# A change to a kernel

A Trainium2 kernel in Tile for eight cores. Each change is traced through the code before it is run; then its result is given, and at the end why.

## The inputs

From the reference program:

~~~python
kernel_name = 'mk_recurrent_d1_jaxref_r4_88aa77'
~~~

The reference program's inputs, by name, type and shape, before any split over the cores:

~~~text
L0_attn_x_bld: bfloat16 [4, 1024, 256]
L0_attn_Wq: bfloat16 [256, 16, 64]
L0_attn_Wkv_down: bfloat16 [256, 64]
L0_attn_Wk_up: bfloat16 [64, 16, 64]
L0_attn_Wv_up: bfloat16 [64, 16, 64]
L0_attn_Wout: bfloat16 [16, 64, 256]
L0_ffn_wqkv: bfloat16 [2, 256, 1536]
L0_ffn_q_scale: bfloat16 [2, 64]
L0_ffn_k_scale: bfloat16 [2, 64]
L0_ffn_wo: bfloat16 [2, 512, 256]
L0_ffn_ln_g: bfloat16 [2, 256]
L0_ffn_ln_b: bfloat16 [2, 256]
L0_ffn_w1: bfloat16 [2, 256, 1364]
L0_ffn_b1: bfloat16 [2, 1364]
L0_ffn_w2: bfloat16 [2, 682, 256]
L0_ffn_b2: bfloat16 [2, 256]
~~~

## The kernel

This version passes the check below. Parts that the changes do not touch are left out, as marked.

~~~python
import contextlib
import numpy as np
import ml_dtypes
import concourse.bass as bass
import concourse.tile as tile
from concourse import mybir
BF = mybir.dt.bfloat16
F32 = mybir.dt.float32
AF = mybir.ActivationFunctionType
ALU = mybir.AluOpType
AX = mybir.AxisListType
PSUM = bass.MemoryType.PSUM
G8 = [list(range(8))]
# ... lines 14 to 21 left out
def _tables():
    p = np.arange(640) - 128.0
    half = np.arange(0, 64, 2, dtype=np.float64)
    inv = 1.0 / 10000.0 ** (half / 64)
    fr = p[:, None] * inv[None]
    base = (half + 0.4 * 64) / (1.4 * 64)
    sc = base[None] ** ((p - 192.0) / 64.0)[:, None]
    c, s = np.cos(fr), np.sin(fr)
    def pack(cq, ck):
        t = np.stack([cq, ck], 1)
        return t.reshape(5, 128, 128).transpose(1, 0, 2).copy()
    C = pack(8 * np.concatenate([c * sc, c * sc], -1), np.concatenate([c / sc, c / sc], -1))
    S = pack(8 * np.concatenate([-s * sc, s * sc], -1), np.concatenate([-s / sc, s / sc], -1))
# ... lines 35 to 41 stand in the diff
        self.eng = {}
        self.slots = {k: [0.0] * n for k, n in slots.items()}
        self.events = {}
        self.tasks = []
        self.session = False
        self.names, self.log = [], []
    def add(self, gen, prio, t=0.0):
        k = [gen, prio, t, None, len(self.names), 0, None]
        self.names.append(gen.__name__)
        self.log.append([])
        self.tasks.append(k)
        k[3] = next(gen)
    def start_of(self, k):
        r = k[3]
        t = 0.0
        for e in r["need"]:
# ... lines 58 to 60 left out
        for tag, n in r["al"].items():
# ... lines 62 to 67 left out
        t0 = {e: max(t, k[2] + (0.05 if e == k[6] else 0.2), self.eng.get(e, 0.0)) for e, _ in r["eng"]}
        return min((t0[e] + c, t0[e], c, e) for e, c in r["eng"])[1:]
    def rank(self, k):
        r = RANK[k[4]] if self.ranked else []
        return r[k[5]] - k[1] if k[5] < len(r) else -k[1]
    def run(self):
        while self.tasks:
# ... lines 75 to 79 left out
            _, (t, cost, eng), k = best
            r = k[3]
            self.log[k[4]].append(r)
            k[5] += 1
            for tag, n in r["al"].items():
# ... lines 85 to 89 left out
            try:
                k[3] = k[0].send(eng)
            except StopIteration:
                self.tasks.remove(k)
            self.eng[eng] = end
            k[2] = end
            k[6] = eng
            for tag, n in r["fr"].items():
                self.slots[tag] += [end + 0.2] * n
            for e, d in r["ev"].items():
# ... lines 100 to 102 left out
def St(eng, cost, need=(), al=None, fr=None, ev=None, ex=False, gl=None):
    engs = [(eng, cost)] if isinstance(eng, str) else list(zip(eng, cost))
    return dict(eng=engs, need=need, al=al or {}, fr=fr or {}, ev=ev or {}, ex=ex, gl=gl)
def kernel(tc, ins, outs):
    nc = tc.nc
    pe, dve, act, pool, sp = nc.tensor, nc.vector, nc.scalar, nc.gpsimd, nc.sync
# ... lines 109 to 120 left out
    half_d = nc.inline_tensor(np.repeat((np.arange(8) % 2).astype(np.float32)[:, None], 128, 1), "c_half")
    def program(safe, badi):
        es = contextlib.ExitStack()
        with es:
            P = es.enter_context(tc.tile_pool(name=f"persist{int(safe)}", bufs=1))
            W = es.enter_context(tc.tile_pool(name=f"work{int(safe)}", bufs=2))
            W1 = es.enter_context(tc.tile_pool(name=f"work1{int(safe)}", bufs=1))
            W3 = es.enter_context(tc.tile_pool(name=f"work3{int(safe)}", bufs=3))
            W6 = es.enter_context(tc.tile_pool(name=f"work6{int(safe)}", bufs=6))
            W4 = es.enter_context(tc.tile_pool(name=f"work4{int(safe)}", bufs=4))
# ... lines 131 to 133 left out
            EXPSET = "natural_log_exp_and_others"
            NOSYNC = mybir.DependencyInfo(mybir.DependencyClass.NoSync, mybir.DependencyReason.DATA)
            actst = {"pre": act.preload_act_table_set(EXPSET), "seg": []}
            def nosync(frm, to):
                if not (safe or MANUAL):
                    tc.add_manual_dep(frm.ins, to.ins.name, NOSYNC, reason="act tables")
# ... lines 140 to 147 left out
            def mmtile(shape, dt=F32):
                return PMM.tile(shape, dt, name="mm", tag="mm")
            xin = ins["L0_attn_x_bld"]
            x_own = P.tile([128, 4, 256], BF, name="x_own")
# ... lines 152 to 154 left out
            ident = P.tile([128, 128], BF, name="ident")
# ... lines 156 to 162 left out
            w2 = [P.tile([128, 6, 256], BF, name=f"w2{l}") for l in range(2)]
# ... lines 164 to 199 left out
            sp.dma_start(out=vz[0:4, 0:682], in_=ins["L0_ffn_b1"].rearrange("l (a n) -> (l a) n", a=2))
            sp.dma_start(out=vz[4:6, 0:256], in_=ins["L0_ffn_b2"][:, :])
            sp.dma_start(out=vz[6:8, 0:256], in_=ins["L0_ffn_ln_g"][:, :])
            sp.dma_start(out=vz[8:10, 0:256], in_=ins["L0_ffn_ln_b"][:, :])
# ... lines 204 to 206 left out
            ones1 = P.tile([128, 128], BF, name="ones1")
            dve.memset(ones1[:], 1.0)
# ... lines 209 to 223 left out
            def rview(t, size, i, n):
                return t[:, i:i + 2 * (size + 1)].rearrange("p (c n) -> p c n", c=2)[:, :, :n]
# ... lines 226 to 229 left out
            def ln_rstd(g):
                sl = slice(4 * g, 4 * g + 4)
                rsqrt_act(rst[:, sl], mv[:, sl, 1], lnt[:, sl], bias=epst[:])
            def ln_apply(g, xs):
                for n in range(4):
                    m = 4 * g + n
                    dve.tensor_scalar(xn[:, m, :], xs[:, n, :], mv[:, m, 0:1], rst[:, m:m + 1], op0=ALU.subtract, op1=ALU.mult)
            def ln_T(g, c):
                pt = mmtile([128, 4, 128], BF)
                for k in range(4):
                    pe.transpose(pt[:, k, :], xn[:, 4 * g + k, c * 128:(c + 1) * 128], ident[:])
                return pt[:].rearrange("p a b -> p (a b)")
            own_cols = [Hs[0][:, 128:640], Hs[0][:, HS + 129:HS + 641]]
            ln_stats(0, x_own)
            ln_rstd(0)
            ln_apply(0, x_own)
            for c, f in ((0, act.copy), (1, dve.tensor_copy)):
                f(own_cols[c], ln_T(0, c))
            def a_own():
                for c in range(2):
                    yield St("DVE", 0.25, ev={f"xw{c}": 0})
                    dve.tensor_copy(xpad[:, c, bass.ds(half * 512 + 129, 512)], own_cols[c])
            def a_oth():
                yield St("DVE", 1.9)
# ... lines 254 to 256 left out
                yield St("DVE", 1.1)
                ln_apply(1, x_oth)
                for c in range(2):
                    yield St("PE", 0.45, al={"mm": 1})
                    pt = ln_T(1, c)
                    who = yield St(("ACT", "DVE"), (0.5, 0.35), fr={"mm": 1}, ev={f"xo{c}": 0.3})
                    dst = xpad[:, c, bass.ds((1 - half) * 512 + 129, 512)]
                    (act.copy if who == "ACT" else dve.tensor_copy)(dst, pt)
                yield St("DVE", 0.4, ev={"h0": 0}, need=["xo0", "xo1"])
                v = xpad[:, 0, bass.ds((1 - half) * 512 + 129 + 384, 128)]
                dve.tensor_scalar(Hs[0][:, 0:128], v, hv[:, 0:1], None, op0=ALU.mult)
                v = xpad[:, 1, bass.ds((1 - half) * 512 + 129 + 383, 129)]
                dve.tensor_scalar(Hs[0][:, HS:HS + 129], v, hv[:, 0:1], None, op0=ALU.mult)
            TC = [P.tile([128, 5, 2, 64], BF, name=f"TC{l}") for l in range(2)]
            TS = [P.tile([128, 5, 2, 64], BF, name=f"TS{l}") for l in range(2)]
            def b_tab(l):
                c4 = tcb.rearrange("p w (a d) -> p w a d", a=2)
                s5 = tsb.rearrange("p w (a d) -> p w a d", a=2)
                for w in (4, 3, 2, 1, 0):
                    yield St("Pool", 0.8, ev={f"tab{l}{w}": 0})
                    pool.tensor_tensor(TC[l][:, w], c4[:, w], qk_s[l][:], op=ALU.mult)
                    q5 = qk_s[l][:].rearrange("p a (e d) -> p a e d", e=2)
                    pool.tensor_tensor(
                        TS[l][:, w].rearrange("p a (e d) -> p a e d", e=2),
                        s5[:, w].rearrange("p a (e d) -> p a e d", e=2),
                        q5[:, :, ::-1, :], op=ALU.mult)
            cB = [P.tile([128, 1], F32, name=f"cB{l}") for l in range(2)]
            def shift_from_sq(dst, b2, mul):
                pool.tensor_scalar(dst, b2, 1e-12, None, op0=ALU.max)
                eact(dst, dst, AF.Ln)
                eact(dst, dst, AF.Exp, scale=0.5)
                pool.tensor_scalar(dst, dst, -mul, 78.0, op0=ALU.mult, op1=ALU.add)
                pool.tensor_scalar(dst, dst, 0.0, None, op0=ALU.min)
            def b_cb(l):
                yield St("DVE", 0.5)
                s2 = W1.tile([128, 2, 64], F32, name="s2", tag="s2")
                dve.tensor_tensor(s2[:], qk_s[l][:], qk_s[l][:], op=ALU.mult)
                pm = W1.tile([128, 2, 32], F32, name="pm", tag="pm")
                dve.tensor_tensor(pm[:], s2[:, :, 0:32], s2[:, :, 32:64], op=ALU.max)
                pr2 = W1.tile([128, 32], F32, name="pr2", tag="pr2")
                dve.tensor_tensor(pr2[:], pm[:, 0, :], pm[:, 1, :], op=ALU.mult)
                b2 = W.tile([128, 1], F32, name="b2", tag="b2")
                dve.reduce_max(b2[:], pr2[:], axis=AX.X)
                yield St("ACT", 0.8, ex=True, ev={f"cB{l}": 0.6})
                shift_from_sq(cB[l][:], b2[:], 8.2)
            cols = P.tile([128, 6, 16], F32, name="cols")
            NST = 256
            stats = P.tile([128, NST], F32, name="stats")
            scount = [0]
            def stat_slot(n):
# ... lines 307 to 310 left out
            if safe:
                dve.tensor_scalar(hneg[:], hv[:], 1.0, 1e30, op0=ALU.subtract, op1=ALU.mult)
# ... lines 313 to 327 left out
            yTs = [P.tile([128, 4, 512], BF, name=f"yT{Q}", tag=f"yT{Q}") for Q in range(2)]
            MM = {"mm": 1}
            AD = ("ACT", "DVE")
            def cpy(who, o, i):
                (act.copy if who == "ACT" else dve.tensor_copy)(o, i)
            def a_lat():
                yield St("Pool", 0.6, need=["xo0", "xo1", "xw0", "xw1"])
# ... lines 335 to 337 left out
                pool.tensor_copy(wdd[:], wd[:, :, None, :].to_broadcast([128, 2, 2, 64]))
                for Q in range(2):
                    yield St("PE", 0.5, al=MM)
                    ps = mmtile([128, 512])
                    for c in range(2):
                        pe.matmul(ps[:], wdd[:, c].rearrange("p a d -> p (a d)"), xpad[:, c, 129 + 512 * Q:129 + 512 * (Q + 1)], start=(c == 0), stop=(c == 1))
                    who = yield St(AD, (0.5, 0.6), fr=MM, ev={f"latT{Q}": 0})
                    cpy(who, latT[:, 512 * Q:512 * (Q + 1)], ps[:])
                yield St("Pool", 2.1)
                pool.tensor_tensor(lsq[:], latT[:], latT[:], op=ALU.mult)
                for Q in range(2):
                    yield St("PE", 0.3, al=MM)
                    ps = mmtile([128, 512])
                    pe.matmul(ps[:], ones1[:], lsq[:, 512 * Q:512 * (Q + 1)], start=True, stop=True)
                    yield St("DVE", 0.6, fr=MM)
                    dve.reduce_max(lm2[:, Q:Q + 1], ps[:], axis=AX.X)
                yield St("DVE", 0.1, ev={"lm": 0})
                dve.tensor_tensor(lm[:], lm2[:, 0:1], lm2[:, 1:2], op=ALU.max)
            def a_lat2():
                yield St("PE", 0.8, al=MM, need=["latT0"])
                ps = mmtile([128, 8, 64])
# ... lines 359 to 361 left out
                who = yield St(AD, (0.5, 0.6), fr=MM, ev={"lat": 0})
                cpy(who, lat[:, :, 0:64], ps[:])
            def a_wp():
                for src, BD, ev in ((wk_sb, BDk, "bdk"), (wv_sb, BDv, "bdv")):
                    yield St("PE", 0.3, al=MM, need=["latT0"])
                    pt = mmtile([128, 4, 64], BF)
                    for j in range(4):
                        pe.transpose(pt[:, j, :], src[:, j * 128:(j + 1) * 128], ident[0:64, 0:64])
                    yield St("ACT", 0.6, fr=MM, ev={ev: 0})
                    act.copy(BD[0:64, :, 0:64], pt[0:64, :, :])
                    act.copy(BD[64:128, :, 64:128], pt[64:128, :, :])
                for j2 in range(2):
                    yield St("PE", 0.5, al=MM)
                    pt = mmtile([128, 2, 2, 128], BF)
                    for jj in range(2):
                        for c in range(2):
                            pe.transpose(pt[:, jj, c, :], wq_sb[:, c, (2 * j2 + jj) * 128:(2 * j2 + jj + 1) * 128], ident[:])
                    who = yield St(AD, (0.5, 0.35), fr=MM)
                    cpy(who, WqT[:, 2 * j2:2 * j2 + 2, :].rearrange("p j d -> p (j d)"), pt[:].rearrange("p j c d -> p (j c d)"))
                for c in range(2):
                    yield St("PE", 0.3, al=MM)
                    ps = mmtile([128, 4, 128])
# ... lines 384 to 441 left out
            def a_v():
                av = None
                for i, (Q, j, R, si) in enumerate(steps):
                    G = 2 * Q + R
                    diag = si == G
                    yield St("PE", 0.37, need=[f"ax{i}"], al={"av": 1} if si == 0 else None, fr={"pa": 1}, ev={f"un{Q}{j}{R}": 0} if diag else None)
# ... lines 448 to 461 left out
                    yield St("DVE", 0.6, fr={"av": 1}, al=None if R else {"yn": 1}, ev={f"yn{Q}{j}": 0} if R else None)
                    if R == 0:
                        yns[Q, j] = W.tile([128, 4, 128], BF, name="yn", tag="yn")
# ... lines 465 to 469 left out
                    dve.tensor_tensor(yn[:, 2 * R:2 * R + 2, :].rearrange("p q (e d) -> p e q d", e=2), av[:, :, :, 0:64],
                                      rv[:, :, :, None].to_broadcast([128, 2, 2, 64]), op=ALU.mult)
            def softmax_rows(sS, n, pieces):
                mx = W.tile([128, pieces], F32, name="mx", tag="mx")
                v = sS[:, 0:n].rearrange("p (a b) -> p a b", a=pieces)
                dve.reduce_max(mx[:], v, axis=AX.X)
                dve.tensor_tensor(v, v, mx[:, :, None].to_broadcast([128, pieces, n // pieces]), op=ALU.subtract)
                pS = W1.tile([128, 1024], BF, name="pS", tag="pS")
                eact(pS[:, 0:n], sS[:, 0:n], AF.Exp)
                pt = mmtile([128, 8, 128], BF)
                for k in range(n // 128):
                    pe.transpose(pt[:, k, :], pS[:, 128 * k:128 * (k + 1)], ident[:])
                pT = W1.tile([128, 8, 128], BF, name="pT", tag="pT")
                dve.tensor_copy(pT[:, 0:n // 128, :], pt[:, 0:n // 128, :])
                return pT
            def a_safe():
                for Q in range(2):
                    for j in range(4):
                        yield St("PE", 20.0, need=[f"cA{Q}", "lat"], al={"mm": 1, "st": 2, "av": 1, "yn": 1}, fr={"mm": 1, "st": 2, "av": 1}, ex=True, ev={f"yn{Q}{j}": 0})
                        yn = yns[Q, j] = W.tile([128, 4, 128], BF, name="yn", tag="yn")
                        for R in range(2):
                            av = PAV.tile([128, 2, 2, 65], F32, name="av", tag="av")
                            for e in range(2):
                                sl = slice(64 * e, 64 * e + 64)
                                for qt in range(2):
                                    T = 4 * Q + 2 * R + qt
                                    n = 128 * (T + 1)
                                    sp_ = PST.tile([128, 1024], F32, name="st", tag="st")
                                    for c0 in range(0, n, 512):
                                        c1 = min(n, c0 + 512)
                                        pe.matmul(sp_[:, c0:c1], qps[Q][sl, j, 256 * R + 128 * qt:256 * R + 128 * qt + 128], latT[sl, c0:c1], start=True, stop=True)
                                    sS = W1.tile([128, 1024], F32, name="sS", tag="sS")
# ... lines 502 to 510 left out
                            dve.tensor_tensor(yn[:, 2 * R:2 * R + 2, :].rearrange("p q (e d) -> p e q d", e=2), av[:, :, :, 0:64],
                                              rv[:, :, :, None].to_broadcast([128, 2, 2, 64]), op=ALU.mult)
            def a_y(Q):
                for j in range(4):
                    yield St("PE", 0.45, al=MM, fr={"yn": 1}, need=[f"yn{Q}{j}"])
                    pt = mmtile([128, 4, 128], BF)
                    for qt in range(4):
                        pe.transpose(pt[:, qt, :], yns[Q, j][:, qt, :], ident[:])
                    who = yield St(AD, (0.5, 0.35), fr=MM, ev={f"y{Q}{j}": 0})
                    cpy(who, yTs[Q][:, j, :], pt[:].rearrange("p a b -> p (a b)"))
            def a_out(Q):
                for c in range(2):
                    yield St("PE", 0.9, al=MM, need=[f"y{Q}{j}" for j in range(4)] + ["wo20", "wo21"])
                    ps = mmtile([128, 512])
                    for j in range(4):
                        pe.matmul(ps[:], Wo2[:, j, c * 128:(c + 1) * 128], yTs[Q][:, j, :], start=(j == 0), stop=(j == 3))
                    who = yield St(AD, (0.5, 0.6), fr=MM, ev={f"s{Q}{c}": 0})
# ... lines 528 to 541 stand in the diff
                    dve.tensor_tensor(s_own[:, cs], s_all[:, bass.ds(half, 1), cs].rearrange("p a b -> p (a b)"), s_rcv[c][:, bass.ds(partner, 1), :].rearrange("p a b -> p (a b)"), op=ALU.add)
            s_own = P.tile([128, 1024], F32, name="s_own")
            def bcast(dst, src):
                with tc.collective(replica_groups=G8, shared_outs=[dst[:]], sems=1) as cc:
                    (recv,) = cc.sems
                    inc = cc.remote_dma_broadcast_einops(dst[:], src[:], remote_sem=recv, repeat="R p f -> S p R f")
                    cc.wait_inc(recv, inc if isinstance(inc, int) else 16, acquire=[dst[:]])
            KT = [[P.tile([128, 4, 128], BF, name=f"kT{w}") for w in range(5)]] * 2
            VA = [[P.tile([128, 8, 65], BF, name=f"va{w}") for w in range(5)]] * 2
            for l in range(1):
                for w in range(5):
                    if w == 0:
                        pool.tensor_copy(VA[l][w][:, :, 64], hv[:].to_broadcast([128, 8]))
                    else:
                        pool.memset(VA[l][w][:, :, 64:65], 1.0)
# ... lines 557 to 563 stand in the diff
                    return [] if w > 1 else ["h0"]
                return {4: ["y1_1"], 3: ["y1_1", "y1_0"], 2: ["y1_0"], 1: ["y1_0", "halo"], 0: ["halo"]}[w]
            def b_projmm(l, w, a):
                hv_ = hview(Hs[l], HS, 128 * w, 128)
                ps = mmtile([128, 512])
                for c in range(2):
                    pe.matmul(ps[:], hv_[:, c, :], wqkv[l][:, c, a * 512:(a + 1) * 512], start=(c == 0), stop=(c == 1))
                return ps
            def b_v(l, w):
                yield St("PE", 0.6, al=MM, need=b_need(l, w))
                ps = b_projmm(l, w, 2)
                who = yield St(AD, (0.5, 0.6), fr=MM, ev={f"v{l}{w}": 0})
                cpy(who, VA[l][w][:, :, 0:64], ps[:].rearrange("p (h d) -> p h d", d=64))
            def b_qk(l, w):
                aa = (0, 1) if w else (1,)
                na = len(aa)
                yield St("PE", 0.6 * na, al={"mm": na, "bq": 1}, need=b_need(l, w))
# ... lines 581 to 588 left out
                for a in aa:
                    who = yield St(("Pool", "ACT"), (1.1, 0.55))
# ... lines 591 to 593 left out
                    else:
                        pool.tensor_tensor(sq[a][:], qb[a][:], qb[a][:], op=ALU.mult)
                for a in aa:
                    yield St("DVE", 0.6)
                    dve.reduce_sum(n2[:, a, :], sq[a][:].rearrange("p (h d) -> p h d", d=64), axis=AX.X)
# ... lines 599 to 601 left out
                eact(nn, nn, AF.Ln, scale=float(2.0 ** 24))
                eact(rv, nn, AF.Exp, scale=-0.5, bias=k24[:])
                for a in aa:
                    yield St("DVE", 1.3, need=[f"tab{l}{w}"])
                    qr = W3.tile([128, 8, 64], BF, name="qr", tag="qr")
                    dve.tensor_tensor(qr[:], qb[a][:].rearrange("p (h d) -> p h d", d=64), rr[:, a, :, None].to_broadcast([128, 8, 64]), op=ALU.mult)
                    qc = W3.tile([128, 512], BF, name="qc", tag="qc")
                    qs = W3.tile([128, 512], BF, name="qs", tag="qs")
                    dve.tensor_tensor(qc[:].rearrange("p (h d) -> p h d", d=64), qr[:], TC[l][:, w, a, None, :].to_broadcast([128, 8, 64]), op=ALU.mult)
                    dve.tensor_tensor(qs[:].rearrange("p (h e d) -> p h e d", e=2, d=32),
                                      qr[:].rearrange("p h (e d) -> p h e d", e=2)[:, :, ::-1, :],
                                      TS[l][:, w, a, None, :].rearrange("p h (e d) -> p h e d", e=2).to_broadcast([128, 8, 2, 32]), op=ALU.mult)
                    yield St("PE", 0.6, al={"mm": 1, "qT": 1} if a == 0 else MM, fr={"bq": 1} if a == aa[-1] else None)
                    pt = mmtile([128, 4, 128])
                    for j in range(4):
                        pe.matmul(pt[:, j, :], qc[:, j * 128:(j + 1) * 128], ident[:], start=True, stop=False)
                        pe.matmul(pt[:, j, :], qs[:, j * 128:(j + 1) * 128], ident[:], start=False, stop=True)
                    who = yield St(AD, (0.5, 0.6), fr=MM, ev={f"{'qk'[a]}{l}{w}": 0})
                    if a == 0:
                        QTs[l, w] = W3.tile([128, 4, 128], BF, name="qT", tag="qT")
                        cpy(who, QTs[l, w][:], pt[:])
                    else:
                        cpy(who, KT[l][w][:], pt[:])
            def b_attn(l, w):
                yield St("PE", 0.4, al={"st": 1, "pa": 2, "at": 1}, need=[f"k{l}{w}", f"k{l}{w - 1}", f"q{l}{w}", f"v{l}{w}", f"v{l}{w - 1}"])
# ... lines 627 to 630 left out
                on = W.tile([128, 4, 2, 64], BF, name="on", tag="on")
                sls = [slice(0, 64), slice(64, 128)]
                def sc(b):
                    st2[b] = PST.tile([128, 2, 4, 128], F32, name="st", tag="st")
                    if b:
                        for m in range(2):
                            for e in range(2):
                                pe.matmul(st2[b][:, e], msk_t[sls[e], m, :], msk_t[sls[e], 2 + m, None, :].to_broadcast([64, 4, 128]), start=(m == 0), stop=False, skip_group_check=True)
# ... lines 639 to 641 left out
                def ex(b):
                    p2 = W6.tile([128, 2, 4, 128], BF, name="pa", tag="pa")
                    eact(p2[:], st2[b][:], AF.Exp, bias=cB[l][:])
# ... lines 645 to 648 left out
                def pv(e):
                    av = mmtile([128, 4, 65])
                    avs.append(av)
# ... lines 652 to 654 left out
                def nrm(e):
# ... lines 656 to 659 left out
                    dve.tensor_tensor(on[:, :, e, :], av[:, :, 0:64], rc[:, :, None].to_broadcast([128, 4, 64]), op=ALU.mult)
                def soft():
                    sc(0)
                    yield St("ACT", 1.0, ex=True, fr={"st": 1}, need=[f"cB{l}"])
                    ex(0)
                    yield St("PE", 0.6, al={"st": 1}, fr={"qT": 1})
# ... lines 666 to 668 left out
                    yield St("PE", 0.3, al=MM)
                    pv(0)
                    yield St("DVE", 0.6, fr=MM)
                    nrm(0)
                    yield St("PE", 0.3, al=MM, fr={"pa": 2})
                    pv(1)
                    yield St("DVE", 0.6, fr=MM)
                    nrm(1)
                def exact():
                    yield St("PE", 10.0, ex=True, fr={"st": 1, "pa": 2, "qT": 1}, al={"mm": 2})
                    for e in range(2):
# ... lines 680 to 683 left out
                        sS = W1.tile([128, 1024], F32, name="sS", tag="sS")
# ... lines 685 to 688 left out
                        if w == 1:
                            dve.tensor_scalar(v[:, :, 0], v[:, :, 0], hneg[:, 0:1], None, op0=ALU.add)
                        pT = softmax_rows(sS, 1024, 4)
                        av = mmtile([128, 4, 65])
                        avs.append(av)
# ... lines 694 to 697 left out
                    yield St("DVE", 0.1, fr={"mm": 2})
                yield from (exact() if safe else soft())
                yield St("PE", 0.45, al=MM)
                pt = mmtile([128, 4, 128], BF)
                for j in range(4):
                    pe.transpose(pt[:, j, :], on[:, j].rearrange("p e d -> p (e d)"), ident[:])
                who = yield St(AD, (0.5, 0.35), fr=MM)
                oT = W.tile([128, 4, 128], BF, name="oT", tag="oT")
                cpy(who, oT[:], pt[:])
                yield St("PE", 0.6, al=MM, fr={"at": 1})
                ps = mmtile([128, 2, 128])
                for c in range(2):
                    for j in range(4):
                        pe.matmul(ps[:, c, :], wo[l][:, j, c * 128:(c + 1) * 128], oT[:, j, :], start=(j == 0), stop=(j == 3))
                yield St("DVE", 0.35, fr=MM, ev={f"x2{l}{w}": 0})
                p0 = 128 * (w - 1)
                dve.tensor_tensor(rview(H2[l], H2S, p0, 128), ps[:], rview(Hs[l], HS, 128 * w, 128), op=ALU.add)
            def b_ffn(l, g):
                p0, n = 256 * g, 256
                hh = hview(H2[l], H2S, p0, n)
                yield St("PE", 0.25, al=MM, need=[f"x2{l}{w}" for w in ((4, 3, 2) if g else (2, 1))] + ([] if g else [f"col{l}"]))
                ps = mmtile([128, n])
# ... lines 720 to 725 stand in the diff
                dve.tensor_tensor(sq[:], hc[:], hc[:], op=ALU.mult)
                yield St("PE", 0.25, al=MM)
                ps = mmtile([128, n])
                for c in range(2):
                    pe.matmul(ps[:], onesm[:], sq[:, c, :], start=(c == 0), stop=(c == 1))
                yield St("ACT", 0.8, ex=True, fr=MM)
                ve = W.tile([128, n], F32, name="ve", tag="ve")
                rs = W.tile([128, n], BF, name="rs", tag="rs")
                rsqrt_act(rs[:], ps[:], ve[:], bias=epst[:])
                yield St("DVE", 0.9)
                hn = W.tile([128, 2, n], BF, name="hn", tag="hn")
                dve.tensor_tensor(hn[:], hc[:], rs[:, None, :].to_broadcast([128, 2, n]), op=ALU.mult)
                for c in range(2):
                    dve.tensor_scalar(hn[:, c, :], hn[:, c, :], cols[:, c, 6 + l:7 + l], cols[:, c, 8 + l:9 + l], op0=ALU.mult, op1=ALU.add)
                hT = W.tile([128, 6, n], BF, name="hT", tag="hT")
                pss = {}
                def mm1(i):
                    ps = pss[i] = mmtile([128, 2, n])
# ... lines 744 to 746 left out
                gels = []
                ges = {}
                def gelu(i):
                    ge = ges[i] = W3.tile([128, n], BF, name="ge", tag="ge")
                    r = act.activation(ge[:], pss[i][:, 1, :], AF.Gelu, bias=cols[:, i, 2 * l + 1:2 * l + 2])
                    if i == 0:
                        for q in actst["seg"]:
                            nosync(r, q)
                        actst["seg"] = []
                    else:
                        nosync(r, gels[0])
                    gels.append(r)
                yield St("PE", 1.0, al={"mm": 2}, need=[])
                mm1(0)
                mm1(1)
                for i in range(6):
                    last = i == 5
                    lastg = l == 1 and g == 0
                    fin = last and lastg
                    yield St("ACT", 0.65, gl="begin" if i == 0 else ("end" if last and not fin else None), fr=MM if i >= 4 else None,
                             need=["yn13"] if lastg and i == 0 else [], ev={"gopen": 0} if lastg and i == 0 else None)
                    gelu(i)
                    actst["gels"] = gels
                    if last:
                        if not fin:
                            pre = act.preload_act_table_set(EXPSET)
                            for q in gels:
                                nosync(pre, q)
                            actst["pre"] = pre
# ... lines 776 to 781 stand in the diff
                    for i in range(6):
                        pe.matmul(ps[:, c, :], w2[l][:, i, c * 128:(c + 1) * 128], hT[:, i, :], start=(i == 0), stop=(i == 5))
                yield St("DVE", 0.8, fr=MM, ev={f"y{l + 1}_{g}": 0})
                res = rview(H2[l], H2S, p0, n)
                if l == 0:
                    dst = rview(Hs[1], HS, 128 + p0, n)
                else:
                    if not gts:
                        gts.append(P.tile([128, 2, 512], F32, name="gT", tag="xsb"))
                    dst = gts[0][:, :, p0:p0 + n]
                for c in range(2):
                    dve.scalar_tensor_tensor(dst[:, c, :], ps[:, c, :], cols[:, c, 4 + l:5 + l], res[:, c, :], op0=ALU.add, op1=ALU.add)
            def b_col(l):
                yield St("Pool", 0.3, need=[f"x2{l}4"], ev={f"colx{l}": 8.0})
                r = send_col(l)
                yield St("DVE", 0.2, need=[f"colx{l}"], ev={f"col{l}": 0})
                recv_col(l, r)
            def b_halo():
                yield St("Pool", 0.6, need=["y1_1", "tab00", "tab10"], ev={"halox": 9.0})
# ... lines 801 to 805 left out
                bcast(m2r, m2s)
                yield St("DVE", 0.4, need=["halox"], ev={"halo": 0})
                rv = m2r[:, bass.ds(partner, 1), :].rearrange("p a b -> p (a b)")
                dve.tensor_scalar(Hs[1][:, 0:128], rv[:, 0:128], hv[:, 0:1], None, op0=ALU.mult)
                dve.tensor_scalar(Hs[1][:, HS:HS + 129], rv[:, 128:257], hv[:, 0:1], None, op0=ALU.mult)
            def b_cols():
                yield St("PE", 0.2, al=MM, need=["k04"])
                pt = mmtile([128, 6, 16])
                for i in range(6):
                    pe.matmul(pt[:, i, :], vz[:, i * 128:(i + 1) * 128], ident[:, 0:16], start=True, stop=True)
                yield St("DVE", 0.2, fr=MM)
                dve.tensor_copy(cols[:], pt[:])
            def recv_col(l, rcv):
                dve.tensor_scalar(H2[l][:, H2S:H2S + 1], rcv[:, bass.ds(partner, 1), :].rearrange("p a b -> p (a b)"), hv[:, 0:1], None, op0=ALU.mult)
            def send_col(l):
                m = P.tile([128, 1], BF, name=f"ms{l}")
                r = P.tile([128, 8, 1], BF, name=f"mr{l}")
                pool.tensor_copy(m[:], H2[l][:, H2S + 512:H2S + 513])
                bcast(r, m)
# ... lines 825 to 873 stand in the diff
                D.add(gen, PA0 + 0.01 * i)
            for i, gen in enumerate(((a_safe(),) if safe else (a_s(), a_x(), a_v())) + (a_y(0), a_y(1), a_out(0), a_out(1), a_exch())):
                D.add(gen, PA1 + 0.01 * i)
            pr = PB
            for l in range(2):
                for w in (4, 3, 2, 1, 0):
                    D.add(b_qk(l, w), pr)
                    D.add(b_v(l, w), pr + 0.01)
                    if w < 4:
                        D.add(b_attn(l, w + 1), pr - 0.01)
                    pr += 0.02
                D.add(b_ffn(l, 1), pr - 0.06)
                D.add(b_ffn(l, 0), pr - 0.03)
                D.add(b_col(l), PB)
            D.add(b_halo(), PB)
            D.add(b_cols(), PB)
            for g in (1, 0):
                D.add(b_final(g), PB)
            if not safe:
                D.add(b_flag(), 0.0)
            with tc.manual_schedule(engines=None if safe else MANUAL) if safe or MANUAL else contextlib.nullcontext():
                D.run()
    with tc.tile_pool(name="flag", bufs=1) as FP:
        badi = FP.tile([128, 1], mybir.dt.int32, name="badi")
        program(False, badi)
        reg = nc.values_load(badi[0:1, 0:1])
        with tc.If(reg > 0):
            program(True, None)
~~~

## The check

Each version is built for the chip and then run in the instruction-level simulator with its race detector on. The run must end, and the outputs must be finite and agree with the reference within bounds. A version can fail by a data race, a semaphore race, a deadlock, NaN or inf, wrong values, a read of memory that it has not written, or a refusal by the build. The simulator fills memory that was never written with NaN and refuses most reads of bytes that still belong to an earlier tile. Tile gives a tile its slot at its first write; tiles of one tag take their slots in the order in which the code first writes them, while other ready work may be reordered; a deadlock over slots is found when the kernel is built. The race detector takes semaphore waits and drains, with what follows from them, as order. Queue order serves between TensorE's matmuls and transposes, except in the row-tile case below; on another engine it does not order a compute instruction's write after an earlier compute instruction's read, whatever the distance. It also counts as data races, when nothing orders them, two engines on one PSUM bank and 32-partition quadrant, reads included; two matmuls from different row tiles of one tiling mode into one bank and quadrant; and two Pool instructions in which different Q7 cores both read or both write the same 16 partitions, the cores being counted from each operand's start partition. A wait on an engine's compute instruction covers its earlier compute instructions. Most reads of SBUF or PSUM bytes last written under another tensor's name are refused, padding included.

## Change 1, to the kernel above

~~~diff
--- before.py
+++ after.py
@@ -35,7 +35,7 @@
     return C.astype(np.float32), S.astype(np.float32)
 WINDOW = 0.3
 MANUAL = None
-RANK = [[35.6, 34.6, 28.2, 27.2, 22.6], [52.8, 51.8, 50.8, 49.8, 48.8], [77.6, 76.9], [13.4, 12.7], [82.1, 81.7], [107.1, 105.0, 104.4, 103.1, 102.5, 101.8, 101.1, 92.3], [95.1, 94.3, 93.6, 91.7, 91.0, 90.2, 87.9, 87.4, 86.6, 86.1, 85.3], [68.3, 67.3], [93.0, 92.5, 91.7, 91.2, 90.4, 89.7, 89.0, 88.3, 87.6, 87.1, 86.4, 85.9], [83.0, 82.3, 81.5, 80.2, 79.7, 78.9, 78.2, 77.4, 76.1, 75.6, 74.8, 74.1, 73.3, 72.0, 71.5, 70.7, 70.0, 69.2, 67.9, 67.4, 66.6], [69.2, 68.5, 67.7, 66.4, 65.9, 65.1, 64.4, 63.6, 62.3, 61.8, 61.0, 60.3, 59.5, 58.2, 57.7, 56.9, 56.2, 55.4, 54.1, 53.6, 52.8], [-8.6, -9.1, -9.9, -10.4], [66.3, 65.3, 64.1, 63.1, 62.1, 60.9, 59.9, 58.9, 57.7, 56.7, 55.7, 54.5, 53.5, 52.3, 51.1, 50.1, 48.9, 47.7, 46.5, 45.5, 44.3, 43.1, 42.1, 40.9, 39.7, 38.5, 37.5, 36.3, 35.1, 34.1, 32.9, 31.7, 30.5, 29.5, 28.3, 27.1, 26.1, 24.9, 23.7, 22.5], [65.6, 64.6, 63.4, 62.4, 61.4, 60.2, 59.2, 58.2, 57.0, 56.0, 55.0, 53.8, 52.8, 51.6, 50.4, 49.4, 48.2, 47.0, 45.8, 44.8, 43.6, 42.4, 41.4, 40.2, 39.0, 37.8, 36.8, 35.6, 34.4, 33.4, 32.2, 31.0, 29.8, 28.8, 27.6, 26.4, 25.4, 24.2, 23.0, 21.8], [54.6, 54.0, 53.2, 52.7, 52.1, 51.3, 50.7, 49.9, 49.3, 48.8, 48.0, 47.4, 46.6, 46.0, 45.5, 44.7, 44.1, 43.3, 42.7, 42.2, 41.4, 40.8, 40.2, 39.7, 38.9, 38.3, 37.7, 37.1, 36.6, 35.8, 35.2, 34.6, 34.1, 33.3, 32.7, 32.1, 31.6, 31.0, 30.2, 29.6, 29.0, 28.5, 27.7, 27.1, 26.5, 26.0, 25.4, 24.6, 24.0, 23.5, 22.9, 22.1, 21.5, 20.9, 20.4, 19.8], [19.1, 18.5, 17.8, 17.1, 16.5, 15.8, 15.1, 14.5], [24.7, 24.1, 23.4, 22.7, 22.0, 21.4, 20.7, 20.1], [13.7, 12.6, 11.8, 10.7], [13.2, 12.1, 11.3, 10.2], [8.9, 8.3, 7.9, 7.3, -1.4, -2.2], [97.0, 95.6, 94.8, 94.0, 92.7, 91.4, 90.6, 89.8, 89.1, 87.6, 86.8, 86.0, 84.5, 83.7], [76.1, 75.3], [94.5, 93.1, 92.3, 91.5, 90.2, 88.9, 88.1, 87.3, 86.6, 85.1, 84.3, 83.5, 82.0, 81.2], [119.0, 118.2], [80.7, 80.1, 78.9, 78.1, 76.9, 76.4, 75.6, 75.1, 74.3, 73.6, 72.9, 72.1], [204.4, 203.0, 202.2, 201.4, 200.1, 198.8, 198.0, 197.2, 196.5, 195.0, 194.2, 193.4, 191.9, 191.1], [75.2, 74.4], [73.6, 73.0, 71.8, 71.0, 69.8, 69.3, 68.5, 68.0, 67.2, 66.5, 65.8, 65.1], [86.9, 85.5, 84.7, 83.9, 82.6, 81.3, 80.5, 79.7, 79.0, 77.5, 76.7, 75.9, 74.4, 73.6], [77.8, 77.0], [71.4, 70.8, 69.6, 68.8, 67.6, 67.1, 66.3, 65.8, 65.0, 64.3, 63.6, 62.9], [73.1, 72.3, 71.5, 70.2, 69.4, 68.7, 67.2, 66.4], [74.8, 74.0], [92.4, 91.8, 90.6, 89.8, 88.6, 88.1, 87.3, 86.8, 86.0, 85.3, 84.6, 83.8], [96.4, 96.0, 94.7, 94.3, 93.3, 92.2, 91.0, 90.1, 89.3, 88.4, 87.6, 86.7, 85.9, 84.1], [62.2, 61.7, 60.5, 60.1, 59.1, 58.0, 56.8, 55.9, 55.1, 54.2, 53.4, 52.5, 51.7, 49.9], [64.5, 56.0], [49.7, 48.3, 47.5, 46.7, 45.4, 44.1, 43.3, 42.5, 41.8, 40.3, 39.5, 38.7, 37.2, 36.4], [35.1, 34.3], [48.4, 47.0, 46.2, 45.4, 44.1, 42.8, 42.0, 41.2, 40.5, 39.0, 38.2, 37.4, 35.9, 35.1], [35.9, 35.1], [35.5, 34.9, 33.7, 32.9, 31.7, 31.2, 30.4, 29.9, 29.1, 28.4, 27.7, 26.9], [40.6, 39.2, 38.4, 37.6, 36.3, 35.0, 34.2, 33.4, 32.7, 31.2, 30.4, 29.6, 28.1, 27.3], [38.9, 38.1], [26.8, 26.2, 25.0, 24.2, 23.0, 22.5, 21.7, 21.2, 20.4, 19.7, 19.0, 18.2], [42.3, 40.9, 40.1, 39.3, 38.0, 36.7, 35.9, 35.1, 34.4, 32.9, 32.1, 31.3, 29.8, 29.0], [-2.7, -3.5], [27.2, 26.6, 25.4, 24.6, 23.4, 22.9, 22.1, 21.6, 20.8, 20.1, 19.4, 18.6], [30.3, 29.5, 28.7, 27.4, 26.6, 25.9, 24.4, 23.6], [-44.0, -44.8], [16.4, 15.8, 14.6, 13.8, 12.6, 12.1, 11.3, 10.8, 10.0, 9.3, 8.6, 7.8], [18.4, 17.9, 16.7, 16.3, 15.3, 14.2, 13.0, 12.1, 11.3, 10.4, 9.6, 8.8, 7.9, 6.1], [27.5, 27.0, 25.8, 25.4, 24.4, 23.3, 22.1, 21.2, 20.4, 19.5, 18.7, 17.9, 17.0, 15.2], [1.4, -7.1], [52.2, 42.4], [14.3, 13.9], [-2.6, -3.4, -4.8, -5.5, -6.1], [-20.1, -20.9, -22.3, -23.0, -23.6], [15.7, 15.0, 6.5, 6.1]]
+RANK = [[35.6, 34.6, 28.2, 27.2, 22.6], [52.8, 51.8, 50.8, 49.8, 48.8], [77.6, 76.9], [13.4, 12.7], [82.1, 81.7], [107.1, 105.0, 104.4, 103.1, 102.5, 101.8, 101.1, 92.3], [95.1, 94.3, 93.6, 91.7, 91.0, 90.2, 87.9, 87.4, 86.6, 86.1, 85.3], [68.3, 67.3], [93.0, 92.5, 91.7, 91.2, 90.4, 89.7, 89.0, 88.3, 87.6, 87.1, 86.4, 85.9], [83.0, 82.3, 81.5, 80.2, 79.7, 78.9, 78.2, 77.4, 76.1, 75.6, 74.8, 74.1, 73.3, 72.0, 71.5, 70.7, 70.0, 69.2, 67.9, 67.4, 66.6], [69.2, 68.5, 67.7, 66.4, 65.9, 65.1, 64.4, 63.6, 62.3, 61.8, 61.0, 60.3, 59.5, 58.2, 57.7, 56.9, 56.2, 55.4, 54.1, 53.6, 52.8], [-8.6, -9.1, -9.9, -10.4], [66.3, 65.3, 64.1, 63.1, 62.1, 60.9, 59.9, 58.9, 57.7, 56.7, 55.7, 54.5, 53.5, 52.3, 51.1, 50.1, 48.9, 47.7, 46.5, 45.5, 44.3, 43.1, 42.1, 40.9, 39.7, 38.5, 37.5, 36.3, 35.1, 34.1, 32.9, 31.7, 30.5, 29.5, 28.3, 27.1, 26.1, 24.9, 23.7, 22.5], [65.6, 64.6, 63.4, 62.4, 61.4, 60.2, 59.2, 58.2, 57.0, 56.0, 55.0, 53.8, 52.8, 51.6, 50.4, 49.4, 48.2, 47.0, 45.8, 44.8, 43.6, 42.4, 41.4, 40.2, 39.0, 37.8, 36.8, 35.6, 34.4, 33.4, 32.2, 31.0, 29.8, 28.8, 27.6, 26.4, 25.4, 24.2, 23.0, 21.8], [54.6, 54.0, 53.2, 52.7, 52.1, 51.3, 50.7, 49.9, 49.3, 48.8, 48.0, 47.4, 46.6, 46.0, 45.5, 44.7, 44.1, 43.3, 42.7, 42.2, 41.4, 40.8, 40.2, 39.7, 38.9, 38.3, 37.7, 37.1, 36.6, 35.8, 35.2, 34.6, 34.1, 33.3, 32.7, 32.1, 31.6, 31.0, 30.2, 29.6, 29.0, 28.5, 27.7, 27.1, 26.5, 26.0, 25.4, 24.6, 24.0, 23.5, 22.9, 22.1, 21.5, 20.9, 20.4, 19.8], [19.1, 18.5, 17.8, 17.1, 16.5, 15.8, 15.1, 14.5], [24.7, 24.1, 23.4, 22.7, 22.0, 21.4, 20.7, 20.1], [13.7, 12.6, 11.8, 10.7], [13.2, 12.1, 11.3, 10.2], [8.9, 7.9, 7.3, -1.4, -2.2], [97.0, 95.6, 94.8, 94.0, 92.7, 91.4, 90.6, 89.8, 89.1, 87.6, 86.8, 86.0, 84.5, 83.7], [76.1, 75.3], [94.5, 93.1, 92.3, 91.5, 90.2, 88.9, 88.1, 87.3, 86.6, 85.1, 84.3, 83.5, 82.0, 81.2], [119.0, 118.2], [80.7, 80.1, 78.9, 78.1, 76.9, 76.4, 75.6, 75.1, 74.3, 73.6, 72.9, 72.1], [204.4, 203.0, 202.2, 201.4, 200.1, 198.8, 198.0, 197.2, 196.5, 195.0, 194.2, 193.4, 191.9, 191.1], [75.2, 74.4], [73.6, 73.0, 71.8, 71.0, 69.8, 69.3, 68.5, 68.0, 67.2, 66.5, 65.8, 65.1], [86.9, 85.5, 84.7, 83.9, 82.6, 81.3, 80.5, 79.7, 79.0, 77.5, 76.7, 75.9, 74.4, 73.6], [77.8, 77.0], [71.4, 70.8, 69.6, 68.8, 67.6, 67.1, 66.3, 65.8, 65.0, 64.3, 63.6, 62.9], [73.1, 72.3, 71.5, 70.2, 69.4, 68.7, 67.2, 66.4], [74.8, 74.0], [92.4, 91.8, 90.6, 89.8, 88.6, 88.1, 87.3, 86.8, 86.0, 85.3, 84.6, 83.8], [96.4, 96.0, 94.7, 94.3, 93.3, 92.2, 91.0, 90.1, 89.3, 88.4, 87.6, 86.7, 85.9, 84.1], [62.2, 61.7, 60.5, 60.1, 59.1, 58.0, 56.8, 55.9, 55.1, 54.2, 53.4, 52.5, 51.7, 49.9], [64.5, 56.0], [49.7, 48.3, 47.5, 46.7, 45.4, 44.1, 43.3, 42.5, 41.8, 40.3, 39.5, 38.7, 37.2, 36.4], [35.1, 34.3], [48.4, 47.0, 46.2, 45.4, 44.1, 42.8, 42.0, 41.2, 40.5, 39.0, 38.2, 37.4, 35.9, 35.1], [35.9, 35.1], [35.5, 34.9, 33.7, 32.9, 31.7, 31.2, 30.4, 29.9, 29.1, 28.4, 27.7, 26.9], [40.6, 39.2, 38.4, 37.6, 36.3, 35.0, 34.2, 33.4, 32.7, 31.2, 30.4, 29.6, 28.1, 27.3], [38.9, 38.1], [26.8, 26.2, 25.0, 24.2, 23.0, 22.5, 21.7, 21.2, 20.4, 19.7, 19.0, 18.2], [42.3, 40.9, 40.1, 39.3, 38.0, 36.7, 35.9, 35.1, 34.4, 32.9, 32.1, 31.3, 29.8, 29.0], [-2.7, -3.5], [27.2, 26.6, 25.4, 24.6, 23.4, 22.9, 22.1, 21.6, 20.8, 20.1, 19.4, 18.6], [30.3, 29.5, 28.7, 27.4, 26.6, 25.9, 24.4, 23.6], [-44.0, -44.8], [16.4, 15.8, 14.6, 13.8, 12.6, 12.1, 11.3, 10.8, 10.0, 9.3, 8.6, 7.8], [18.4, 17.9, 16.7, 16.3, 15.3, 14.2, 13.0, 12.1, 11.3, 10.4, 9.6, 8.8, 7.9, 6.1], [27.5, 27.0, 25.8, 25.4, 24.4, 23.3, 22.1, 21.2, 20.4, 19.5, 18.7, 17.9, 17.0, 15.2], [1.4, -7.1], [52.2, 42.4], [14.3, 13.9], [-2.6, -3.4, -4.8, -5.5, -6.1], [-20.1, -20.9, -22.3, -23.0, -23.6], [15.7, 15.0, 6.5, 6.1]]
 class Driver:
     def __init__(self, slots, ranked):
         self.ranked = ranked
@@ -528,14 +528,18 @@
                     cpy(who, s_all[:, Q, c * 512:(c + 1) * 512], ps[:])
             def a_exch():
                 s_rcv = [P.tile([128, 8, 512], BF, name=f"s_rcv{c}", tag=f"rcv{c}") for c in range(2)]
+                s_snd = None
                 for c in range(2):
                     cs = slice(512 * c, 512 * c + 512)
                     yield St("DVE", 0.4, need=[f"s0{c}", f"s1{c}", "s01"])
                     if c == 0:
                         s_snd = P.tile([128, 1024], BF, name="s_snd", tag="yT0")
                     dve.tensor_copy(s_snd[:, cs], s_all[:, bass.ds(1 - half, 1), cs].rearrange("p a b -> p (a b)"))
-                    yield St("Pool", 0.2, ev={f"sx{c}": 9.0})
-                    bcast(s_rcv[c], s_snd[:, cs])
+                yield St("Pool", 5.0, ev={"sx0": 0.0, "sx1": 0.8})
+                with tc.collective(replica_groups=G8, shared_outs=[s_rcv[0][:], s_rcv[1][:]], sems=2) as cc:
+                    incs = [cc.remote_dma_broadcast_einops(s_rcv[c][:], s_snd[:, 512 * c:512 * c + 512], remote_sem=cc.sems[c], repeat="R p f -> S p R f") for c in range(2)]
+                    for c in range(2):
+                        cc.wait_inc(cc.sems[c], incs[c] if isinstance(incs[c], int) else 16, acquire=[s_rcv[c][:]])
                 for c in range(2):
                     cs = slice(512 * c, 512 * c + 512)
                     yield St("DVE", 0.6, need=[f"sx{c}"], ev={f"sown{c}": 0})
@@ -557,7 +561,6 @@
             H2S = 514
             H2 = [P.tile([128, 3 * H2S + 8], BF, name=f"H2_{l}") for l in range(2)]
             gts = []
-            obs = []
             QTs = {}
             def b_need(l, w):
                 if l == 0:
@@ -720,6 +723,8 @@
                 for c in range(2):
                     pe.matmul(ps[:], onesm[:], hh[:, c, :], start=(c == 0), stop=(c == 1))
                 yield St("DVE", 1.0, fr=MM)
+                if l == 1 and g == 0:
+                    pool.tensor_scalar(b2h[:], cols[:, 0:2, 5], 0.5, None, op0=ALU.mult)
                 hc = W.tile([128, 2, n], BF, name="hc", tag="hc")
                 dve.tensor_tensor(hc[:], hh, ps[:, None, :].to_broadcast([128, 2, n]), op=ALU.subtract)
                 sq = W.tile([128, 2, n], BF, name="hsq", tag="hsq")
@@ -776,6 +781,16 @@
                     dve.scalar_tensor_tensor(hT[:, i, :], pss[i][:, 0, :], cols[:, i, 2 * l:2 * l + 1], ges[i][:], op0=ALU.add, op1=ALU.mult)
                     if i + 2 < 6:
                         mm1(i + 2)
+                if l == 1 and g == 0:
+                    yield St("PE", 0.6, al={"mm": 2}, ev={"y2_0": 0})
+                    for c in range(2):
+                        lps.append(mmtile([128, n]))
+                        pe.matmul(lps[c][:], ident[:], rview(H2[l], H2S, p0, n)[:, c, :], start=True, stop=False)
+                        for i in range(5):
+                            pe.matmul(lps[c][:], w2[l][:, i, c * 128:(c + 1) * 128], hT[:, i, :], start=False, stop=False)
+                    for c in range(2):
+                        pe.matmul(lps[c][:], w2[l][:, 5, c * 128:(c + 1) * 128], hT[:, 5, :], start=False, stop=True)
+                    return
                 yield St("PE", 1.6, al=MM)
                 ps = mmtile([128, 2, n])
                 for c in range(2):
@@ -825,49 +840,59 @@
                 return r
             def b_final(g):
                 p0 = 256 * g
+                nf = 2 if g and not safe else 0
+                sg = s_own[:].rearrange("p (c n) -> p c n", c=2)[:, :, p0:p0 + 256]
+                pr = W.tile([128, 2, 256], BF, name="pr", tag="pr")
+                th = W1.tile([128, 2, 256], F32, name="th", tag="th")
+                u = W1.tile([128, 2, 256], F32, name="u", tag="u")
                 yield St("ACT", 0.55, need=[f"y2_{g}", "gopen"])
-                gv = gts[0][:, :, p0:p0 + 256]
-                th = W1.tile([128, 2, 256], F32, name="th", tag=f"th")
-                r = act.activation(th[:], gv, AF.Tanh, scale=0.5)
-                nosync(r, actst["gels"][0])
-                yield St("DVE", 1.3, need=["sown0", "sown1"])
-                u = W1.tile([128, 2, 256], F32, name="u", tag="u")
-                dve.scalar_tensor_tensor(u[:], th[:], 1.0, gv, op0=ALU.add, op1=ALU.mult)
-                pr = W.tile([128, 2, 256], BF, name="pr", tag="pr")
-                dve.scalar_tensor_tensor(pr[:], u[:], 0.5, s_own[:].rearrange("p (c n) -> p c n", c=2)[:, :, p0:p0 + 256], op0=ALU.mult, op1=ALU.mult)
+                if g:
+                    r = act.activation(th[:], gts[0][:, :, p0:p0 + 256], AF.Tanh, scale=0.5)
+                    nosync(r, actst["gels"][0])
+                    yield St("DVE", 1.3, need=["sown0", "sown1"])
+                    dve.scalar_tensor_tensor(u[:], th[:], 1.0, gts[0][:, :, p0:p0 + 256], op0=ALU.add, op1=ALU.mult)
+                    dve.tensor_tensor(pr[:], u[:], sg, op=ALU.mult)
+                else:
+                    for c in range(2):
+                        r = act.activation(th[:, c, :], lps[c][:], AF.Tanh, scale=0.5, bias=b2h[:, c:c + 1])
+                        nosync(r, actst["gels"][0])
+                    yield St("DVE", 1.3, need=["sown0", "sown1"], fr={"mm": 2})
+                    for c in range(2):
+                        dve.scalar_tensor_tensor(u[:, c, :], lps[c][:], cols[:, c, 5:6], sg[:, c, :], op0=ALU.add, op1=ALU.mult)
+                    for c in range(2):
+                        dve.scalar_tensor_tensor(pr[:, c, :], th[:, c, :], 1.0, u[:, c, :], op0=ALU.add, op1=ALU.mult)
                 yield St("PE", 0.45, al=MM)
                 pt = mmtile([128, 2, 2, 128], BF)
-                for k in range(2):
-                    for c in range(2):
+                for c in range(2):
+                    for k in range(2):
                         pe.transpose(pt[:, k, c, :], pr[:, c, k * 128:(k + 1) * 128], ident[:])
-                yield St("DVE", 0.4, fr=MM)
-                if not obs:
-                    obs.append(P.tile([128, 4, 256], BF, name="ob", tag="yT1"))
-                ob = obs[0]
-                dve.tensor_tensor(ob[:, 2 * g:2 * g + 2, :], pt[:].rearrange("p k c d -> p k (c d)"), x_own[:, 2 * g:2 * g + 2, :], op=ALU.add)
-                yield St("Pool", 0.3)
-                orcv = P.tile([128, 8, 512], BF, name=f"orcv{g}", tag=f"rcv{g}")
-                bcast(orcv, ob[:, 2 * g:2 * g + 2, :].rearrange("p k d -> p (k d)"))
+                yield St("DVE", 0.4, fr=MM, need=["flag"] if nf else [])
+                ob = P.tile([128, 1024], BF, name=f"ob{g}", tag=f"yT{g}")
+                dve.scalar_tensor_tensor(ob[:, 0:512].rearrange("p (k d) -> p k d", k=2), pt[:].rearrange("p k c d -> p k (c d)"), 0.5, x_own[:, 2 * g:2 * g + 2, :], op0=ALU.mult, op1=ALU.add)
+                if nf:
+                    dve.tensor_copy(ob[:, 512:514], fs[:].to_broadcast([128, 2]))
+                yield St("Pool", 3.5)
+                orcv = P.tile([128, 8, 512 + nf], BF, name=f"orcv{g}", tag=f"rcv{g}")
+                bcast(orcv, ob[:, 0:512 + nf])
+                orcvs[g] = orcv
                 for b in range(4):
                     for hf in range(2):
-                        eng = sp if (b * 2 + hf) % 2 else act
                         r0 = 512 * hf + 256 * g
-                        eng.dma_start(out=out[b, r0:r0 + 256, :].rearrange("(k p) d -> p k d", p=128), in_=orcv[:, 2 * b + hf, :].rearrange("p (k d) -> p k d", k=2))
+                        sp.dma_start(out=out[b, r0:r0 + 256, :].rearrange("(k p) d -> p k d", p=128), in_=orcv[:, 2 * b + hf, 0:512].rearrange("p (k d) -> p k d", k=2))
+                if g == 0 and not safe:
+                    ps = mmtile([128, 8])
+                    pe.matmul(ps[:], ones1[:], orcvs[1][:, :, 512], start=True, stop=True)
+                    dve.reduce_max(sm[:], ps[:], axis=AX.X)
+                    dve.tensor_copy(badi[:], sm[:])
             def b_flag():
                 yield St("DVE", 0.5, need=[f"x21{w}" for w in (1, 2, 3, 4)] + ["yn13"], ev={"flag": 0})
-                sm = P.tile([128, 1], F32, name="sm")
                 dve.reduce_max(sm[:], stats[:, 0:scount[0]], axis=AX.X)
-                fs = P.tile([128, 1], BF, name="fs")
                 dve.tensor_scalar(fs[:], sm[:], 1e30, None, op0=ALU.is_gt)
-                yield St("Pool", 0.3, ev={"flagx": 8.0})
-                fr = P.tile([128, 8, 1], BF, name="fr")
-                bcast(fr, fs)
-                yield St("PE", 0.2, al=MM, need=["flagx"])
-                ps = mmtile([128, 8])
-                pe.matmul(ps[:], ones1[:], fr[:, :, 0], start=True, stop=True)
-                yield St("DVE", 0.2, fr=MM)
-                dve.reduce_max(sm[:], ps[:], axis=AX.X)
-                dve.tensor_copy(badi[:], sm[:])
+            lps = []
+            orcvs = {}
+            sm = P.tile([128, 1], F32, name="sm")
+            fs = P.tile([128, 1], BF, name="fs")
+            b2h = P.tile([128, 2], F32, name="b2h")
             D = Driver({"mm": 3, "st": 2, "av": 1, "pa": 6, "bq": 2, "qT": 3, "at": 2, "yn": 2}, bool(RANK) and not safe)
             PB, PA0, PA1 = 0.0, 0.0, 0.0
             for i, gen in enumerate((b_tab(0), b_tab(1), b_cb(0), b_cb(1), a_own(), a_oth(), a_lat(), a_lat2(), a_wp(), a_qproj(0), a_qproj(1), a_wo2())):
~~~

### Trace

**Step 1. The hunks in order.**
- `RANK`: only the `a_exch` list changes, from six entries to five, `[8.9, 7.9, 7.3, -1.4, -2.2]`.
- `a_exch`: both halves of `s_snd` (tag `yT0`) are copied first. One collective with `sems=2` then sends into `s_rcv[0]` and `s_rcv[1]` (tags `rcv0`, `rcv1`).
- `obs` is removed.
- `b_ffn`, first place: for l=1, g=0, Pool writes the new `b2h` [128,2] from `cols[:, 0:2, 5]`.
- `b_ffn`, second place: for l=1, g=0, two `mm` tiles `lps[0..1]` [128,256] F32 take the residual through `ident` plus w2. The generator then returns.
- `b_final`: g=0 reads `lps`, g=1 reads `gts`. The factor 0.5 moves. `ob{g}` has tag `yT{g}`, and `orcv1` grows to [128,8,514] to carry the flag. All stores go to `sp`.
- `b_flag`: its own broadcast goes. `sm`, `fs`, `b2h`, `lps` and `orcvs` are made before the Driver.

**Step 2. Yield counts and names.** `a_exch` now yields DVE, DVE, Pool, DVE, DVE, which is five and matches the new list. `b_flag` yields once. `rank` indexes by `k[5]` and tolerates both a surplus and a shortage. `add` calls `next(gen)`, so the head of `b_final` runs at once: `s_own` is made earlier, and `lps` and `orcvs` are used only after the first yield. `pr` is local to the generator. No `obs` use remains in the printed code.

**Step 3. The joined exchange.** c=0 copies columns 0..511 and c=1 copies 512..1023. The two sends read exactly those slices. Can one wait be met by the other send's increments? Send c carries `remote_sem=cc.sems[c]`, and `cc.wait_inc(cc.sems[c], incs[c] ..., acquire=[s_rcv[c][:]])` waits on the same one, so the sends for c=0 and c=1 never share a counter. The Trainium skill's DMA page asks for exactly that: with a shared semaphore, early completions of one transfer can fill the count of another. Each consumer reads `s_rcv[c]`, the tile acquired by its own wait. The event delays 0.0 and 0.8 are only model times.

**Step 4. Tag `yT0` is now reused twice.** First writes in code order are `yTs[0]`, `s_snd`, `ob0`. `s_snd` is written after `need ... "s01"`, so `a_out(0)` has already been emitted with its reads of `yTs[0]`. Could `ob0` overwrite `s_snd` while the remote send reads it? `ob0` is written in the fourth step of `b_final(0)`, after `need=["sown0", "sown1"]`, hence after the exchange is traced. The slot release depends on every accessor of `s_snd`, and the send takes `s_snd[:, 512 * c:512 * c + 512]` as its operand. How the collective marks the end of its local read is not printed. The printed dependency is the tile access, and no line bypasses it. `ob1` follows `yTs[1]` in `yT1`, and `a_out(1)` precedes `sown` in the same way.

**Step 5. PSUM accumulation in `lps`.** For c=0: `ident` with start, then i=0..4. For c=1 the same. Then i=5 with stop for each. Two groups are open at once; does the second start clear the first? Each `mmtile` is its own tile, and PSUM tiles are padded to a bank, so the groups have different banks. Each row is 256 x 4 = 1024 bytes, which fits one bank. `hT[:, 5, :]` is written by the DVE step before this yield. `ident` and H2 are both BF and the contraction is 128.

**Step 6. Two engines on one `lps` bank.** ACT reads `lps[c][:]` for tanh, and DVE reads the same bank for `u`. Neither needs the other's result, so are the reads unordered? In the code, both tanh calls come before both DVE reads, on the same tensors. Tile's bank tracking serializes two engines on one bank within a tensor, reads included, so DVE waits for ACT.

**Step 7. Slots of `mm`.** There are three. `lps` holds two from `al={"mm": 2}` until `fr={"mm": 2}` at the DVE step, which needs `sown`. `a_y(1)`, `a_out(1)` and `b_final(1)` each take one at a time and free it in their next step, so the third slot serves them. Events force `a_out` code before the `sown` steps, so `final(1)`'s `pt` cannot sit in front of `a_out`. The pss tiles of i=4,5 are consumed by the DVE lines before `lps`. No cycle appears.

**Step 8. `th` and `u`, one buffer each.** `th0` waits for `u1`'s read of `th1`, which is traced after the exchange. Could ACT block on `th0` before an ACT copy of `a_out`? In the normal program `MANUAL = None`, so other ready work may pass. In the safe program order is held; there `a_safe` (priority 0.0) and `a_out` (0.03, 0.04) rank before all of layer 1's `b_attn`, whose priority grows by 0.02 per window. `gopen` needs x21 of layer 1, so the exchange lies well ahead of it.

**Step 9. Arithmetic.** `lps` = residual + w2·hT. tanh gets 0.5·lps + `b2h`, with `b2h` = 0.5·`cols[:, c, 5]`; the old path used `4 + l` = 5, the same column. `u` = (lps + b2)·s and `pr` = (th+1)·u, twice the gated value. For g=1, `u` = (th+1)·g and `pr` = u·s, again doubled. The output step multiplies by 0.5 before adding `x_own`. The results agree with the old code. The DVE instructions have at most one PSUM input each; Pool's `b2h` touches SBUF only, F32 and starting at partition 0.

**Step 10. The flag.** `fs` is written under `ev={"flag": 0}`, and g=1's `ob` step needs `flag`. `ob[:, 512:514]` is filled, and `bcast(orcv, ob[:, 0:512 + nf])` sends 514 columns into 514. Thus `orcvs[1][:, :, 512]` holds eight cores' flags, the rhs is [128,8], and `ps` [128,8] is reduced to `sm` and copied to `badi`. Is `orcvs[1]` set before g=0 asks? `final(1)` has ranks from -2.6 against -20.1, its input `y2_1` comes earlier, and `flag` needs x21 and `yn13`, which precede the last FFN's completion. The scheduling lines are partly left out, but the ranks put `final(1)` first. The safe program has `nf` = 0 and skips the flag.

**Step 11. Reuse of `rcv0` and `rcv1`.** `s_rcv[c]` is read by the `s_own` adds before `final` writes `orcv`; the remote write is declared in `shared_outs=[dst[:]]`. `rcv1` grows by 32 bytes and the columns read are all received. Stores read columns 0:512 only. g=0 never reads `gts`; g=1 reads 256..511, which `b_ffn(1, 1)` writes.

**Step 12. Weighing.** No certain fault was found. The riskiest new access is the `ob0` write into the slot of `s_snd`, closed by `need=["sown0", "sown1"]` together with the send's operand `s_snd`. Next is the shared read of `lps`, closed by the tile's bank tracking. What remains is the collective builder's unseen treatment of two semaphores in one collective. The forecast is a pass.

Verdict before the run: it passes the check (chance of passing: 77 in 100).

### Result

The version passed the check.

## Why change 1 passed

A near version read memory that it had not written, or went out of bounds:

~~~text
concourse.bass_interp.WorkerFailure: Worker process crashed during simulation: 1 (exit code 1), 2 (exit code 1), 3 (exit code 1), 5 (exit code 1), 6 (exit code 1), 7 (exit code 1), 8 (exit code 1)
Worker 1 raised RuntimeError: Attempt to read data for sbuf tensor cols_242 (id: 47) accessed memory that's uninitialized
(The other workers' errors are in this exception's `raised`, and on stderr.)
~~~

From that version to this one:

~~~diff
--- before.py
+++ after.py
@@ -290,6 +290,4 @@
             def b_cb(l):
                 yield St("DVE", 0.5)
-                if l == 0:
-                    dve.tensor_scalar(b2h[:], cols[:, 0:2, 5], 0.5, None, op0=ALU.mult)
                 s2 = W1.tile([128, 2, 64], F32, name="s2", tag="s2")
                 dve.tensor_tensor(s2[:], qk_s[l][:], qk_s[l][:], op=ALU.mult)
@@ -726,4 +724,6 @@
                     pe.matmul(ps[:], onesm[:], hh[:, c, :], start=(c == 0), stop=(c == 1))
                 yield St("DVE", 1.0, fr=MM)
+                if l == 1 and g == 0:
+                    pool.tensor_scalar(b2h[:], cols[:, 0:2, 5], 0.5, None, op0=ALU.mult)
                 hc = W.tile([128, 2, n], BF, name="hc", tag="hc")
                 dve.tensor_tensor(hc[:], hh, ps[:, None, :].to_broadcast([128, 2, n]), op=ALU.subtract)
~~~

The place where this version could most easily have broken is the new operand `b2h`, because it is computed from `cols`, a tile filled late. In the printed lines `cols` is written only by `dve.tensor_copy(cols[:], pt[:])` in `b_cols`, whose first step needs `k04`.

The near version computed `b2h` in `b_cb` for l == 0, with `dve.tensor_scalar(b2h[:], cols[:, 0:2, 5], 0.5, ...)`. That step needs no event, so it was emitted before the copy. Tile orders a read only after writes already traced, and the run stopped with "sbuf tensor cols_242 ... uninitialized".

Here the read is a Pool instruction in the l == 1, g == 0 pass of `b_ffn`. That generator's first step needs `x2` events of layer 1. Layer 1's windows 4 and 3 wait for `y1_1`, which `b_ffn(0, 1)` sets, and windows 2 and 1 for `y1_0` of `b_ffn(0, 0)`. Both of those already read `cols` for their own scale and bias, and both come after `k04`: `b_ffn(0, 1)` needs `x204`, which `b_attn(0, 4)` sets after `k04`, and `b_ffn(0, 0)` needs `col0`, whose sender needs `x204`.

No printed `need` names the `cols` copy itself. `b_cols` was emitted earlier by the driver's choice, and the passing run confirms that. Semaphores from the traced write then order Pool's read.

On a chip. No chip run of this version is shown, and a pass in the simulator leaves that open.

The trace in hindsight. The forecast was right, but no step closed the risk that the near version hit. Step 9 treats `b2h` for column, engine and dtype only, and never asks who writes `cols` before the read; step 12 ranks `ob0` and `lps` as riskiest instead. Step 6 rests on bank tracking, which the Tile notes support. Steps 8 and 10 rest partly on scheduling lines left out, and step 4 on the collective's unprinted local read. Step 3 holds: each send has its own semaphore, and `acquire=[s_rcv[c][:]]` makes this core's later reads of that buffer wait for its count. The pass settles the doubt over two semaphores in one collective for the simulator only.

To carry over. When a change adds an operand derived from a tile filled by another generator, find that tile's writer and check that the driver emits it before the new read; a step without a `need` can be emitted first.
